# A change to a kernel

A Trainium2 kernel in Tile for eight cores. Each change is traced through the code before it is run; then its result is given, and at the end why.

## The inputs

From the reference program:

~~~python
kernel_name = 'mk_decoder_postln_d1_seqx_r8_6c7853'
~~~

The reference program's inputs, by name, type and shape, before any split over the cores:

~~~text
x: bfloat16 [32, 64, 256]
ctx_512: bfloat16 [32, 64, 64]
L0_attn_Wq: bfloat16 [256, 256]
L0_attn_bq: bfloat16 [256]
L0_attn_Wk: bfloat16 [256, 256]
L0_attn_bk: bfloat16 [256]
L0_attn_Wv: bfloat16 [256, 256]
L0_attn_bv: bfloat16 [256]
L0_attn_Wo: bfloat16 [256, 256]
L0_attn_bo: bfloat16 [256]
L0_attn_alibi_slopes: bfloat16 [16]
L0_ffn_gate_w: bfloat16 [64, 256]
L0_ffn_w_gate_up: bfloat16 [64, 352, 256]
L0_ffn_w_down: bfloat16 [64, 256, 176]
L0_ffn_ws_gate_up: bfloat16 [704, 256]
L0_ffn_ws_down: bfloat16 [256, 352]
~~~

## The kernel

This version passes the check below.

~~~python
import numpy as np
import concourse.bass as bass
from concourse import mybir
from concourse.kernels.custom_comms import mesh
BF = mybir.dt.bfloat16
F16 = mybir.dt.float16
F32 = mybir.dt.float32
ALU = mybir.AluOpType
AF = mybir.ActivationFunctionType
AX = mybir.AxisListType
C = 64
NEG = -30000.0
def input_shard_spec():
    ax = ("core_a", "core_b", "hbm")
    return {
        "x": (ax, None, None),
        "ctx_512": (ax, None, None),
        "L0_ffn_w_gate_up": (ax, None, None),
        "L0_ffn_w_down": (ax, None, None),
    }
def bc(ap, axis, n):
    u = ap.unsqueeze(axis)
    shape = list(u.shape)
    shape[axis] = n
    return u.broadcast_to(shape)
def np_bf16(a):
    import ml_dtypes
    return np.asarray(a, dtype=np.float32).astype(ml_dtypes.bfloat16)
def kernel(tc, ins, outs):
    nc = tc.nc
    G = [list(range(8))]
    V, S, PL, PE = nc.vector, nc.scalar, nc.gpsimd, nc.tensor
    p = np.arange(128)
    ident_np = np.eye(128)
    tri_np = (p[:, None] < p[None, :]).astype(np.float32)
    causal_np = np.where((p[:, None] % 64) >= np.arange(64)[None, :], 0.0, NEG).astype(np.float16)
    kmask_np = (p[:, None] // 8 % 4 == np.arange(4)[None, :]).astype(np.float32)
    words = np.concatenate([
        np_bf16(ident_np).view(np.uint16), np_bf16(tri_np).view(np.uint16),
        causal_np.view(np.uint16), kmask_np.view(np.uint16).reshape(128, 8)], 1)
    import ml_dtypes
    ctab = nc.inline_tensor(np.ascontiguousarray(words).view(ml_dtypes.bfloat16), name="ctab")
    aug = np.zeros((3, 2, 4, 4, 32), np.float32)
    aug[2, 0, :, :, 17] = 1.0
    aug[1, 1, :, :, 16] = 1.0
    pos = np.tile(np.arange(64), 4)
    posr_np = np.stack([np.ones(256), pos, -pos])
    rtab = nc.inline_tensor(np_bf16(np.concatenate([aug.reshape(3, 1024), posr_np], 1)), name="rtab")
    sel_np = (np.arange(64)[:, None, None] % 32 == np.arange(8)[None, :, None]) * np.ones((64, 8, 64))
    stab = nc.inline_tensor(np_bf16(sel_np.reshape(64, 512)), name="stab")
    with tc.sbuf_pool(name="sb", bufs=1) as sb, tc.sbuf_pool(name="wk", bufs=2) as wk, \
            tc.psum_pool(name="ps", bufs=6) as ps, tc.psum_pool(name="pa", bufs=1) as pa:
        def T(shape, dt, name, tag=None):
            return sb.tile(shape, dt, name=name, tag=tag or name)
        def PS(shape, dt, name):
            return ps.tile(shape, dt, name=name, tag="ps")
        def zero(eng, ap):
            eng.memset(ap, 0.0)
        xflat = ins["x"][:].rearrange("b s d -> (b s) d")
        dum = T([128, 8], F32, "dum")
        augt = T([128, 2, 4, 128], BF, "augt")
        posr = T([128, 256], BF, "posr")
        WqP = T([128, 2, 2, 512], BF, "WqP", tag="QT")
        V.memset(augt[:].rearrange("p a g c -> p (a g c)").bitcast(F32), 0.0)
        V.memset(posr[:].bitcast(F32), 0.0)
        V.memset(dum[:], 0.0)
        S.activation(dum[:, 0:1], dum[:, 1:2], AF.Tanh)
        x_tm = T([128, 2, 256], BF, "x_tm")
        nc.scalar.dma_start(out=x_tm[:], in_=xflat.rearrange("(t p) d -> p t d", p=128))
        WT = {n: T([128, 2, 256], BF, n + "T") for n in ("Wq", "Wk", "Wv", "Wo")}
        for n in ("Wq", "Wk", "Wv", "Wo"):
            nc.sync.dma_start_transpose(out=WT[n][:], in_=ins["L0_attn_" + n][:, :])
        ct = T([128, 328], BF, "ct")
        nc.scalar.dma_start(out=ct[:], in_=ctab[:, :])
        ident, tri = ct[:, 0:128], ct[:, 128:256]
        cmt = ct[:, 256:320].bitcast(F16)
        cft = ct[:, 320:328].bitcast(F32)
        nc.scalar.dma_start(out=augt[0:3].rearrange("p a g c -> p (a g c)"), in_=rtab[:, 0:1024])
        nc.scalar.dma_start(out=posr[0:3], in_=rtab[:, 1024:1280])
        bia = T([1, 5, 256], BF, "bia")
        for i, n in enumerate(("bq", "bk", "bv", "bo")):
            PL.dma_start(out=bia[:, i, :], in_=ins["L0_attn_" + n][:].rearrange("(o c) -> o c", o=1))
        PL.dma_start(out=bia[:, 4, 0:16], in_=ins["L0_attn_alibi_slopes"][:].rearrange("(o h) -> o h", o=1))
        ctx_dup = T([128, 4, 64], BF, "ctx_dup")
        cb2 = ins["ctx_512"][:].rearrange("b s d -> s b d")
        PL.dma_start(out=ctx_dup[0:64], in_=cb2)
        PL.dma_start(out=ctx_dup[64:128], in_=cb2)
        sel = T([64, 8, 64], BF, "sel")
        PL.dma_start(out=sel[:], in_=stab[:, :].rearrange("p (h k) -> p h k", h=8))
        gT = T([128, 2, 64], BF, "gT")
        nc.sync.dma_start_transpose(out=gT[:], in_=ins["L0_ffn_gate_w"][:, :])
        wsT = T([128, 2, 704], BF, "wsT")
        nc.sync.dma_start_transpose(out=wsT[:], in_=ins["L0_ffn_ws_gate_up"][:, :])
        wgT = T([128, 2, 2816], BF, "wgT")
        nc.sync.dma_start_transpose(out=wgT[:], in_=ins["L0_ffn_w_gate_up"][:].rearrange("e f h -> (e f) h"))
        wd_flat = ins["L0_ffn_w_down"][:].rearrange("e h f -> (e h f)")
        wd_rows = ins["L0_ffn_w_down"][:].rearrange("e h f -> (e h) f")
        wsd = T([128, 3, 256], BF, "wsd")
        for m, c0 in enumerate((0, 128, 224)):
            nc.sync.dma_start_transpose(out=wsd[:, m:m + 1, :], in_=ins["L0_ffn_ws_down"][:, c0:c0 + 128])
        wd1 = T([128, 1, 2048], BF, "wd1")
        nc.sync.dma_start_transpose(out=wd1[:], in_=wd_rows[:, 0:128])
        wd2e = T([128, 1, 1792], BF, "wd2e")
        nc.sync.dma_start_transpose(
            out=wd2e[:], in_=wd_flat[112:112 + 1792 * 176].rearrange("(r f) -> r f", f=176)[:, 0:128])
        wd2o = T([128, 1, 2048], BF, "wd2o")
        nc.sync.dma_start_transpose(out=wd2o[:], in_=wd_rows[:, 48:176])
        engs = mybir.EngineType
        with tc.manual_schedule(engines={engs.PE, engs.Activation, engs.DVE, engs.Pool}):
            zero(V, WqP[:].rearrange("p w k c -> p (w k c)").bitcast(F32))
            V_bd = T([128, 4, 8, 34], BF, "V_bd")
            zero(PL, V_bd[:].rearrange("p b m c -> p (b m c)").bitcast(F32))
            bvt = T([128, 2, 256], BF, "bvt")
            zero(PL, bvt[:].rearrange("p a c -> p (a c)").bitcast(F32))
            ctx_bd = T([128, 4, 8, 18], BF, "ctx_bd")
            zero(PL, ctx_bd[:].rearrange("p b m c -> p (b m c)").bitcast(F32))
            for tl, c in ((V_bd, 32), (ctx_bd, 16)):
                PL.memset(tl[0:64, :, :, c:c + 1], 1.0)
                PL.memset(tl[64:128, :, :, c + 1:c + 2], 1.0)
            mhalf = T([128, 2], F32, "mhalf")
            PL.memset(mhalf[:], -0.5)
            onesm = T([128, 128], BF, "onesm")
            PL.memset(onesm[:], 1.0)
            lg = T([128, 2, 66], F32, "lg")
            SENT = -3.0e38
            PL.memset(lg[:, :, 64:66], SENT)
            a16 = lambda i: augt[0:1, i].rearrange("p g (i c) -> p i g c", i=4)
            qkT = [T([128, 4, 256], BF, f"qkT{w}") for w in range(2)]
            xT = T([128, 2, 256], BF, "xT")
            xTp = PS([128, 2, 256], BF, "xTp")
            for t in range(2):
                for kt in range(2):
                    PE.transpose(xTp[:, kt, t * 128:(t + 1) * 128], x_tm[:, t, kt * 128:(kt + 1) * 128], ident)
            V.tensor_copy(xT[:], xTp[:])
            for w, n in enumerate(("Wq", "Wk")):
                for kt in range(2):
                    V.tensor_copy(
                        WqP[:, w, kt, :].rearrange("p (g i c) -> p g i c", g=4, i=4)[:, :, :, 0:16],
                        WT[n][:, kt, :].rearrange("p (i g c) -> p g i c", i=4, g=4))
                V.tensor_copy(a16(w)[:, :, :, 0:16], bia[:, w, :].rearrange("p (i g c) -> p i g c", i=4, g=4))
                V.tensor_copy(a16(w)[:, :, :, 16 + w], bia[:, 4, 0:16].rearrange("p (i g) -> p i g", i=4))
            V.tensor_copy(bvt[0:1], bia[:, 2:4, :])
            for w, n in enumerate(("Wq", "Wk")):
                for half in range(2):
                    pq = PS([128, 2, 256], F32, "pq")
                    for gg in range(2):
                        g = half * 2 + gg
                        for kt in range(2):
                            PE.matmul(pq[:, gg, :], lhsT=WqP[:, w, kt, g * 128:(g + 1) * 128], rhs=xT[:, kt, :],
                                      start=(kt == 0), stop=False)
                        PE.matmul(pq[:, gg, :], lhsT=augt[:, w, g, :], rhs=posr[:, :], start=False, stop=True)
                    if half == 0:
                        V.tensor_copy(qkT[w][:, 0:2, :], pq[:])
                    else:
                        S.copy(qkT[w][:, 2:4, :], pq[:])
            qT, kT = qkT
            Sb = [PS([128, 2, 4, 64], F32, f"S{i}") for i in range(4)]
            th = T([128, 2, 16, 64], F16, "th", tag="A0")
            for t in range(2):
                for g in range(4):
                    for bb in range(2):
                        b = 2 * t + bb
                        for i in range(4):
                            PE.matmul(Sb[i][bb * 64:bb * 64 + 64, t, g, :],
                                      lhsT=qT[32 * i:32 * i + 18, g, b * 64:(b + 1) * 64],
                                      rhs=kT[32 * i:32 * i + 18, g, b * 64:(b + 1) * 64],
                                      start=True, stop=True, skip_group_check=True)
                for i in range(4):
                    S.activation(th[:, t, 4 * i:4 * i + 4, :], Sb[i][:, t], AF.Tanh, scale=1.0 / 120.0)
            ctx_rep = T([128, 2, 8, 4, 8], BF, "ctx_rep")
            for t in range(2):
                for bb in range(2):
                    PL.tensor_copy(ctx_rep[bb * 64:bb * 64 + 64, t],
                                   bc(ctx_dup[bb * 64:bb * 64 + 64, 2 * t + bb, :].rearrange("p (g d) -> p g d", g=8), 2, 4))
            PL.tensor_copy(ctx_bd[0:64, :, :, 0:8], ctx_dup[0:64].rearrange("p b (g d) -> p b g d", g=8))
            PL.tensor_copy(ctx_bd[64:128, :, :, 8:16], ctx_dup[64:128].rearrange("p b (g d) -> p b g d", g=8))
            pv = PS([128, 4, 128], F32, "pv")
            for b in range(4):
                for h2 in range(2):
                    for kt in range(2):
                        PE.matmul(pv[h2 * 64:h2 * 64 + 64, b, :], lhsT=xT[:, kt, b * 64:(b + 1) * 64],
                                  rhs=WT["Wv"][:, kt, :].rearrange("p (m h c) -> p m h c", m=8, h=2)[:, :, h2, :],
                                  start=(kt == 0), stop=False, skip_group_check=True)
                    PE.matmul(pv[h2 * 64:h2 * 64 + 64, b, :], lhsT=posr[:, 0:64],
                              rhs=bvt[:, 0, :].rearrange("p (m h c) -> p m h c", m=8, h=2)[:, :, h2, :],
                              start=False, stop=True, skip_group_check=True)
            pvv = pv[:].rearrange("p b (m c) -> p b m c", m=8)
            S.copy(V_bd[0:64, :, :, 0:16], pvv[0:64])
            S.copy(V_bd[64:128, :, :, 16:32], pvv[64:128])
            pc = PS([128, 2, 2, 128], BF, "pc")
            for t in range(2):
                for hh in range(2):
                    PE.transpose(pc[:, t, hh, :], ctx_rep[:, t].rearrange("p g r d -> p (g r d)")[:, hh * 128:(hh + 1) * 128], ident)
            ctxT = T([128, 2, 2, 128], BF, "ctxT")
            S.copy(ctxT[:], pc[:])
            km = T([128, 2, 2, 4, 128], BF, "km")
            def make_km():
                for h in range(4):
                    V.tensor_scalar(km[:, :, :, h].rearrange("p t h c -> p (t h) c"),
                                    ctxT[:].rearrange("p t h c -> p (t h) c"), cft[:, h:h + 1], None, op0=ALU.mult)
            thm = T([128, 2, 16, 64], F16, "thm", tag="A1")
            mf = T([128, 2, 16, 32], F16, "mf")
            mx = T([128, 2, 16], F32, "mx")
            ths = T([128, 2, 16, 64], F16, "ths", tag="A2")
            Pm = T([128, 2, 16, 64], BF, "Pm", tag="A3")
            oTs = T([128, 2, 256], BF, "oTs")
            x1 = T([128, 2, 256], F32, "x1")
            x1b = T([128, 2, 256], BF, "x1b")
            x1T = T([128, 2, 256], BF, "x1T")
            r2 = T([128, 2, 256], F32, "r2")
            x2 = T([128, 2, 256], F32, "x2")
            x2b = T([128, 2, 256], BF, "x2b")
            x2l = T([128, 2, 256], BF, "x2l")
            x2T = T([128, 2, 256], BF, "x2T")
            t8 = T([128, 2, 8], F32, "t8")
            nm = T([128, 2], F32, "nm")
            ex = T([128, 2, 64], F32, "ex")
            Z = T([128, 2], F32, "Z")
            rep = T([128, 2, 66], F32, "rep")
            mask = T([128, 2, 64], BF, "mask")
            PL.memset(t8[:, :, :], SENT)
            iot = T([128, 2, C, 8], BF, "iot")
            PL.iota(iot[:], pattern=[[0, 2], [1, C], [0, 8]], base=1, channel_multiplier=0, allow_small_or_imprecise_dtypes=True)
            def ln_stats(r, nm_, t):
                st = T([128, 6], F32, f"{nm_}st{t}")
                mv = T([128, 2], F32, f"{nm_}mv{t}")
                ve = T([128, 1], F32, f"{nm_}ve{t}")
                rstd = T([128, 1], F32, f"{nm_}rstd{t}")
                V.bn_stats(st[:], r)
                V.bn_aggr(mv[:], st[:])
                V.tensor_scalar(ve[:], mv[:, 1:2], 1e-5, None, op0=ALU.add)
                PL.tensor_tensor(rstd[:], ve[:], mhalf[:, 0:1], op=ALU.pow)
                return mv, rstd
            def ln_apply(r, st, nm_, t, out_bf, out_f32=None):
                mv, rstd = st
                V.tensor_scalar(out_bf, r, mv[:, 0:1], rstd[:], op0=ALU.subtract, op1=ALU.mult)
                if out_f32 is not None:
                    nb = T([128, 1], F32, f"{nm_}nb{t}")
                    V.scalar_tensor_tensor(nb[:], mv[:, 0:1], -1.0, rstd[:], op0=ALU.mult, op1=ALU.mult)
                    S.activation(out_f32, r, AF.Identity, bias=nb[:], scale=rstd[:])
            nmxs = [T([128, 4, 32], BF, f"nmx{t}") for t in range(2)]
            for t in range(2):
                zero(PL, nmxs[t][:].rearrange("p i c -> p (i c)").bitcast(F32))
            def chain(t):
                V.tensor_tensor(thm[:, t], th[:, t], bc(cmt, 1, 16), op=ALU.add)
                V.tensor_tensor(mf[:, t], thm[:, t, :, 0:32], thm[:, t, :, 32:64], op=ALU.max)
                V.tensor_tensor(mf[:, t, :, 0:16], mf[:, t, :, 0:16], mf[:, t, :, 16:32], op=ALU.max)
                V.tensor_reduce(mx[:, t], mf[:, t, :, 0:16], axis=AX.X, op=ALU.max)
                V.tensor_tensor(ths[:, t], thm[:, t], bc(mx[:, t], 2, 64), op=ALU.subtract)
                S.activation(Pm[:, t], ths[:, t], AF.Exp, scale=30.0)
                yield
                pt = PS([128, 8, 128], BF, "pt")
                for m in range(8):
                    PE.transpose(pt[:, m, :], Pm[:, t, 2 * m:2 * m + 2, :].rearrange("p h k -> p (h k)"), ident)
                PT = wk.tile([128, 8, 128], BF, name="PT", tag="PT")
                V.tensor_copy(PT[:], pt[:])
                yield
                po = PS([128, 8, 34], F32, "po")
                for m in range(8):
                    for bb in range(2):
                        PE.matmul(po[bb * 64:bb * 64 + 64, m, :], lhsT=PT[:, m, bb * 64:bb * 64 + 64],
                                  rhs=V_bd[:, 2 * t + bb, m, :], start=True, stop=True, skip_group_check=True)
                rs = wk.tile([128, 8, 2], F32, name="rs", tag="rs")
                V.reciprocal(rs[:], po[:, :, 32:34])
                ob = wk.tile([128, 256], BF, name="ob", tag="ob")
                V.tensor_tensor(ob[:].rearrange("p (m h d) -> p m h d", m=8, h=2),
                                po[:, :, 0:32].rearrange("p m (h d) -> p m h d", h=2), bc(rs[:], 3, 16), op=ALU.mult)
                yield
                wo = PS([128, 256], F32, "wo")
                PE.matmul(wo[:], lhsT=ident, rhs=x_tm[:, t], start=True, stop=False)
                PE.matmul(wo[:], lhsT=posr[:, 0:128], rhs=bvt[:, 1, :], start=False, stop=False)
                pot = PS([128, 2, 128], BF, "pot")
                for kt in range(2):
                    PE.transpose(pot[:, kt, :], ob[:, kt * 128:(kt + 1) * 128], ident)
                V.tensor_copy(oTs[:, :, t * 128:(t + 1) * 128], pot[:])
                yield
                for kt in range(2):
                    PE.matmul(wo[:], lhsT=oTs[:, kt, t * 128:(t + 1) * 128], rhs=WT["Wo"][:, kt, :],
                              start=False, stop=(kt == 1))
                st = ln_stats(wo[:], "l1", t)
                yield
                ln_apply(wo[:], st, "l1", t, x1b[:, t], x1[:, t])
                x1Tp = PS([128, 2, 128], BF, "x1Tp")
                for hh in range(2):
                    PE.transpose(x1Tp[:, hh, :], x1b[:, t, hh * 128:(hh + 1) * 128], ident)
                V.tensor_copy(x1T[:, :, t * 128:(t + 1) * 128], x1Tp[:])
                yield
                nmx = nmxs[t]
                Px = T([128, 32, 64], BF, f"Px{t}", tag=f"Y{t}")
                pss = []
                for i in range(4):
                    if t == 1 and i >= 2:
                        pp = pa.tile([128, 2, 4, 64], F32, name=f"pss{t}{i}", tag=f"acc{i - 2}")
                    else:
                        pp = PS([128, 2, 4, 64], F32, "pss")
                    pss.append(pp)
                for hh in range(2):
                    for bb in range(2):
                        for i in range(4):
                            PE.matmul(pss[i][bb * 64:bb * 64 + 64, hh],
                                      lhsT=x1T[32 * i:32 * i + 32, hh, t * 128 + bb * 64:t * 128 + bb * 64 + 64],
                                      rhs=km[32 * i:32 * i + 32, t, hh, :, bb * 64:bb * 64 + 64],
                                      start=(hh == 0), stop=False, skip_group_check=True)
                PXT = T([128, 16, 128], BF, f"PXT{t}", tag=f"Y{2 + t}")
                flat = [p_[:].rearrange("p h r k -> p (h r) k") for p_ in pss]
                for hf in range(2):
                    for i in (2 * hf, 2 * hf + 1):
                        V.tensor_reduce(nmx[:, i, 0:8], flat[i], axis=AX.X, op=ALU.max, negate=True)
                    pnm = PS([64, 128], BF, "pnm")
                    PE.transpose(pnm[:], nmx[:, 2 * hf:2 * hf + 2, :].rearrange("p i c -> p (i c)"), ident)
                    yield
                    nmT = T([64, 128], BF, f"nmT{t}{hf}")
                    V.tensor_copy(nmT[:], pnm[:])
                    for i2 in range(2):
                        PE.matmul(flat[2 * hf + i2], lhsT=nmT[32 * i2:32 * i2 + 8, :], rhs=sel[32 * i2:32 * i2 + 8],
                                  start=False, stop=True, skip_group_check=True)
                    for i in (2 * hf, 2 * hf + 1):
                        S.activation(Px[:, i * 8:i * 8 + 8], flat[i], AF.Exp, scale=float(1.0 / np.sqrt(8.0)))
                yield
                for hf in range(2):
                    pt = PS([128, 8, 128], BF, "ptx")
                    for m in range(8):
                        PE.transpose(pt[:, m, :], Px[:, 16 * hf + 2 * m:16 * hf + 2 * m + 2, :].rearrange("p h k -> p (h k)"), ident)
                    if hf == 0:
                        V.tensor_copy(PXT[:, 8 * hf:8 * hf + 8], pt[:])
                    else:
                        S.copy(PXT[:, 8 * hf:8 * hf + 8], pt[:])
                    yield
                pox = PS([128, 16, 18], F32, "pox")
                for m in range(16):
                    i, hh, rp = m // 4, m // 2 % 2, m % 2
                    for bb in range(2):
                        PE.matmul(pox[bb * 64:bb * 64 + 64, hh * 8 + i * 2 + rp, :], lhsT=PXT[:, m, bb * 64:bb * 64 + 64],
                                  rhs=ctx_bd[:, 2 * t + bb, hh * 4 + i, :], start=True, stop=True, skip_group_check=True)
                rx = wk.tile([128, 16, 2], F32, name="rx", tag="rx")
                V.reciprocal(rx[:], pox[:, :, 16:18])
                xo = wk.tile([128, 256], F32, name="xo", tag="xo")
                V.tensor_tensor(xo[:].rearrange("p (m h d) -> p m h d", m=16, h=2),
                                pox[:, :, 0:16].rearrange("p m (h d) -> p m h d", h=2), bc(rx[:], 3, 8), op=ALU.mult)
                V.tensor_tensor(r2[:, t], xo[:], x1[:, t], op=ALU.add)
                st = ln_stats(r2[:, t], "l2", t)
                yield
                ln_apply(r2[:, t], st, "l2", t, x2b[:, t], x2[:, t])
                x2Tp = PS([128, 2, 128], BF, "x2Tp")
                for hh in range(2):
                    PE.transpose(x2Tp[:, hh, :], x2b[:, t, hh * 128:(hh + 1) * 128], ident)
                V.tensor_copy(x2T[:, :, t * 128:(t + 1) * 128], x2Tp[:])
                yield
                plg = PS([128, 64], F32, "plg")
                for hh in range(2):
                    PE.matmul(plg[:], lhsT=x2T[:, hh, t * 128:(t + 1) * 128], rhs=gT[:, hh, :], start=(hh == 0), stop=(hh == 1))
                V.tensor_copy(lg[:, t, 0:64], plg[:])
                t8r = T([128, 8], F32, f"t8r{t}")
                V.max(t8r[:], lg[:, t, 0:64])
                V.tensor_copy(t8[:, t, 0:6], t8r[:, 0:6])
                V.match_replace(rep[:, t, :], in_to_replace=t8[:, t, :], in_values=lg[:, t, :], imm_value=3.0e38)
                V.tensor_scalar(mask[:, t], rep[:, t, 0:64], 3.0e38, None, op0=ALU.is_equal)
                V.tensor_scalar(nm[:, t:t + 1], t8r[:, 0:1], -1.0, None, op0=ALU.mult)
                S.activation(ex[:, t, :], lg[:, t, 0:64], AF.Exp, bias=nm[:, t:t + 1], accum_out=Z[:, t:t + 1])
                yield
            pgs = {}
            def shared_up(t):
                for m, c0 in enumerate((0, 128, 224)):
                    if t == 0:
                        pgs[m] = PS([128, 2, 256], F32, "pgs")
                    for gu in range(2):
                        for hh in range(2):
                            PE.matmul(pgs[m][:, gu, t * 128:(t + 1) * 128], lhsT=wsT[:, hh, gu * 352 + c0:gu * 352 + c0 + 128],
                                      rhs=x2T[:, hh, t * 128:(t + 1) * 128], start=(hh == 0), stop=(hh == 1))
            chains = [chain(0), chain(1)]
            def step(t):
                next(chains[t], None)
            NSTEP = 14
            step(0)
            step(1)
            make_km()
            step(0)
            for k in range(2, NSTEP):
                step(0)
                if k == NSTEP - 1:
                    shared_up(0)
                step(1)
                if k == 7:
                    zero(PL, wsd[0:32, 2, :].bitcast(F32))
                    for ap in (wd2e[0:16, 0, :], wd2e[64:128, 0, :], wd2o[0:64, 0, :], wd2o[64:80, 0, :]):
                        zero(PL, ap.bitcast(F32))
            step(1)
            shared_up(1)
            for t in range(2):
                for _ in chains[t]:
                    raise AssertionError("chain not finished")
            S.activation(dum[:, 2:3], ex[:, 1, 0:1], AF.Silu)
            em = T([128, 2, 64], F32, "em")
            SS = T([128, 2], F32, "SS")
            den = T([128, 2], F32, "den")
            wgt = T([128, 2, 4, 2, 8], BF, "wgt")
            rank = T([128, 2, 4, 2, 8], BF, "rank")
            prk = PS([128, 2, 64], F32, "prk")
            PE.matmul(prk[:, 0, :], lhsT=tri, rhs=mask[:, 0, :], start=True, stop=True)
            PE.matmul(prk[:, 1, :], lhsT=tri, rhs=mask[:, 1, :], start=True, stop=False)
            PE.matmul(prk[:, 1, :], lhsT=onesm[:, :], rhs=mask[:, 0, :], start=False, stop=True)
            jes = lambda ap: ap.rearrange("p (s j e) -> p j e s", s=8, j=4)
            for t in range(2):
                V.scalar_tensor_tensor(rank[:, t], jes(prk[:, t]), 1.0, jes(mask[:, t]), op0=ALU.add, op1=ALU.mult)
            P = T([128, 2, 4, 2, C, 8], BF, "P")
            xsend = [T([128, 8, 2, 128], BF, f"xsend{j}", tag=f"XS{j}") for j in range(4)]
            xrecv = [T([128, 8, 2, 128], BF, f"xrecv{j}", tag=f"A{j}") for j in range(4)]
            ysend = [T([128, 8, 256], BF, f"ysend{j}", tag=f"XS{j}") for j in range(4)]
            yrecv = [T([128, 8, 256], BF, f"yrecv{j}", tag=f"Y{j}") for j in range(4)]
            sact = T([128, 3, 256], BF, "sact")
            QT = T([128, 2, 4, 8, 128], BF, "QT")
            acc = {}
            def make_p(j):
                for t in range(2):
                    V.tensor_tensor(P[:, t, j], iot[:], bc(rank[:, t, j], 2, C), op=ALU.is_equal)
            def dispatch(j):
                for hf in range(2):
                    for hh in range(2):
                        pd = PS([128, 4, 2, 64], F32, "pd")
                        for t in range(2):
                            PE.matmul(pd[:], lhsT=x2b[:, t, hh * 128:(hh + 1) * 128],
                                      rhs=P[:, t, j].rearrange("p e c s -> p s e c")[:, hf * 4:hf * 4 + 4],
                                      start=(t == 0), stop=(t == 1))
                        dst = xsend[j][:, hf * 4:hf * 4 + 4, hh, :]
                        src = pd[:].rearrange("p s e c -> p s (e c)")
                        if hh == 0 and hf == 0:
                            V.tensor_copy(dst, src)
                        else:
                            S.copy(dst, src)
                mesh.tile_mesh_alltoall_device(tc, xrecv[j][:].rearrange("p r h c -> p r (h c)"),
                                               xsend[j][:].rearrange("p r h c -> p r (h c)"),
                                               "R p S f -> S p R f", replica_groups=G, stream=f"x{j}")
            def shared_act():
                for m in range(3):
                    ssil = wk.tile([128, 256], BF, name="ssil", tag="ob")
                    S.activation(ssil[:], pgs[m][:, 0, :], AF.Silu)
                    V.tensor_tensor(sact[:, m, :], pgs[m][:, 1, :], ssil[:], op=ALU.mult)
            def shared_down():
                for t in range(2):
                    acc[t] = pa.tile([128, 256], F32, name=f"acc{t}", tag=f"acc{t}")
                    for m in range(3):
                        PE.matmul(acc[t][:], lhsT=sact[:, m, t * 128:(t + 1) * 128], rhs=wsd[:, m, :], start=(m == 0), stop=False,
                                  skip_group_check=True)
                    for r in (x2b, x2l):
                        PE.matmul(acc[t][:], lhsT=ident, rhs=r[:, t], start=False, stop=False, skip_group_check=True)
            Qs = {}
            def make_q(j):
                for t in range(2):
                    Q = wk.tile([128, 128, 8], BF, name="Q", tag="Q")
                    V.tensor_tensor(Q[:].rearrange("p (e c) s -> p e c s", e=2), P[:, t, j], bc(wgt[:, t, j], 2, C), op=ALU.mult)
                    Qs[t] = Q
            def make_qt(j):
                for t in range(2):
                    pq = PS([128, 8, 128], BF, "pqt")
                    for R in range(8):
                        PE.transpose(pq[:, R, :], Qs[t][:, :, R], ident)
                    S.copy(QT[:, t, j], pq[:])
                if j < 3:
                    make_q(j + 1)
            def combine(t, j):
                for R in range(8):
                    PE.matmul(acc[t][:], lhsT=QT[:, t, j, R, :], rhs=yrecv[j][:, R, :], start=False,
                              stop=(j == 3 and R == 7), skip_group_check=True)
            acts = {j: {} for j in range(4)}
            def glu(gu, tag):
                sg = wk.tile([128, 8, C], BF, name="sg", tag="sg")
                a = wk.tile([128, 8, C], BF, name=tag, tag=tag)
                S.activation(sg[:], gu[0][:], AF.Silu)
                V.tensor_tensor(a[:], gu[1][:], sg[:], op=ALU.mult)
                return a
            def up_rem(j):
                gu = []
                for k in range(2):
                    pg = PS([128, 8, C], F32, f"pr{k}")
                    for hh in range(2):
                        for e2 in range(2):
                            c0 = (2 * j + e2) * 352 + k * 176 + 112
                            PE.matmul(pg[e2 * 64:e2 * 64 + 64], lhsT=wgT[:, hh, c0:c0 + 64],
                                      rhs=xrecv[j][:, :, hh, e2 * 64:(e2 + 1) * 64], start=(hh == 0), stop=(hh == 1))
                    gu.append(pg)
                acts[j]["r"] = glu(gu, "a2")
            def up_main(j):
                for e2 in range(2):
                    e = 2 * j + e2
                    gu = []
                    for k in range(2):
                        pg = PS([128, 8, C], F32, f"pg{k}")
                        for hh in range(2):
                            PE.matmul(pg[:], lhsT=wgT[:, hh, e * 352 + k * 176:e * 352 + k * 176 + 128],
                                      rhs=xrecv[j][:, :, hh, e2 * 64:(e2 + 1) * 64], start=(hh == 0), stop=(hh == 1))
                        gu.append(pg)
                    acts[j][e2] = glu(gu, f"a1{e2}")
            def down(j):
                for rp in range(4):
                    py = PS([128, 2, 256], F32, "py")
                    for r2_ in range(2):
                        r = rp * 2 + r2_
                        for e2 in range(2):
                            e = 2 * j + e2
                            PE.matmul(py[e2 * 64:e2 * 64 + 64, r2_, :], lhsT=acts[j][e2][:, r, :], rhs=wd1[:, 0, e * 256:(e + 1) * 256],
                                      start=True, stop=False, skip_group_check=True)
                        for e2 in range(2):
                            e = 2 * j + e2
                            w2 = wd2e if e2 == 0 else wd2o
                            PE.matmul(py[e2 * 64:e2 * 64 + 64, r2_, :], lhsT=acts[j]["r"][:, r, :], rhs=w2[:, 0, e * 256:(e + 1) * 256],
                                      start=False, stop=True, skip_group_check=True)
                    if rp % 2 == 0:
                        V.tensor_copy(ysend[j][:, rp * 2:rp * 2 + 2, :], py[:])
                    else:
                        S.copy(ysend[j][:, rp * 2:rp * 2 + 2, :], py[:])
                mesh.tile_mesh_alltoall_device(tc, yrecv[j][:], ysend[j][:], "R p S f -> S p R f", replica_groups=G, stream=f"y{j}")
            o = outs[0][:].rearrange("b s d -> (b s) d").rearrange("(r t p) d -> t p r d", p=128, t=2)
            of = T([128, 2, 256], BF, "of")
            def finish(t):
                st = ln_stats(acc[t][:], "l3", t)
                ln_apply(acc[t][:], st, "l3", t, of[:, t])
                every = T([128, 8, 256], BF, f"every{t}")
                for p0 in (0, 64):
                    mesh.tile_mesh_allgather_device(tc, every[p0:p0 + 64], of[p0:p0 + 64, t], "R p f -> S p R f",
                                                    replica_groups=G, stream=f"o{t}{p0}")
                    (nc.sync if p0 == 0 else nc.scalar).dma_start(out=o[t][p0:p0 + 64], in_=every[p0:p0 + 64])
            make_p(0)
            for t in range(2):
                PL.tensor_tensor(x2l[:, t], x2[:, t], x2b[:, t], op=ALU.subtract)
            make_p(1)
            dispatch(0)
            make_p(2)
            dispatch(1)
            make_p(3)
            dispatch(2)
            V.tensor_tensor(em[:], ex[:], mask[:], op=ALU.mult)
            V.tensor_reduce(SS[:], em[:], axis=AX.X, op=ALU.add)
            V.scalar_tensor_tensor(den[:], Z[:], 1e-20, SS[:], op0=ALU.mult, op1=ALU.add)
            V.reciprocal(den[:], den[:])
            for t in range(2):
                V.tensor_scalar(wgt[:, t], jes(em[:, t]), den[:, t:t + 1], None, op0=ALU.mult)
            dispatch(3)
            make_q(0)
            shared_act()
            up_rem(0)
            up_main(0)
            shared_down()
            up_rem(1)
            up_main(1)
            make_qt(0)
            down(0)
            up_rem(2)
            up_main(2)
            make_qt(1)
            down(1)
            up_rem(3)
            up_main(3)
            make_qt(2)
            combine(0, 0)
            down(2)
            make_qt(3)
            down(3)
            for t, j in ((1, 0), (0, 1), (0, 2), (1, 1), (0, 3), (1, 2), (1, 3)):
                combine(t, j)
                if j == 3:
                    finish(t)
~~~

## The check

Each version is built for the chip and then run in the instruction-level simulator with its race detector on. The run must end, and the outputs must be finite and agree with the reference within bounds. A version can fail by a data race, a semaphore race, a deadlock, NaN or inf, wrong values, a read of memory that it has not written, or a refusal by the build. The simulator fills memory that was never written with NaN and refuses most reads of bytes that still belong to an earlier tile. Tile gives a tile its slot at its first write; tiles of one tag take their slots in the order in which the code first writes them, while other ready work may be reordered; a deadlock over slots is found when the kernel is built. The race detector takes semaphore waits and drains, with what follows from them, as order. Queue order serves between TensorE's matmuls and transposes, except in the row-tile case below; on another engine it does not order a compute instruction's write after an earlier compute instruction's read, whatever the distance. It also counts as data races, when nothing orders them, two engines on one PSUM bank and 32-partition quadrant, reads included; two matmuls from different row tiles of one tiling mode into one bank and quadrant; and two Pool instructions in which different Q7 cores both read or both write the same 16 partitions, the cores being counted from each operand's start partition. A wait on an engine's compute instruction covers its earlier compute instructions. Most reads of SBUF or PSUM bytes last written under another tensor's name are refused, padding included.

## Change 1, to the kernel above

~~~diff
--- before.py
+++ after.py
@@ -9,6 +9,7 @@
 AF = mybir.ActivationFunctionType
 AX = mybir.AxisListType
 C = 64
+CAP = 64
 NEG = -30000.0
 def input_shard_spec():
     ax = ("core_a", "core_b", "hbm")
@@ -35,17 +36,18 @@
     tri_np = (p[:, None] < p[None, :]).astype(np.float32)
     causal_np = np.where((p[:, None] % 64) >= np.arange(64)[None, :], 0.0, NEG).astype(np.float16)
     kmask_np = (p[:, None] // 8 % 4 == np.arange(4)[None, :]).astype(np.float32)
-    words = np.concatenate([
-        np_bf16(ident_np).view(np.uint16), np_bf16(tri_np).view(np.uint16),
-        causal_np.view(np.uint16), kmask_np.view(np.uint16).reshape(128, 8)], 1)
-    import ml_dtypes
-    ctab = nc.inline_tensor(np.ascontiguousarray(words).view(ml_dtypes.bfloat16), name="ctab")
-    aug = np.zeros((3, 2, 4, 4, 32), np.float32)
+    pos = np.tile(np.arange(64), 4)
+    posr_np = np.zeros((128, 256))
+    posr_np[0], posr_np[1], posr_np[2] = 1.0, pos, -pos
+    aug = np.zeros((128, 2, 4, 4, 32), np.float32)
     aug[2, 0, :, :, 17] = 1.0
     aug[1, 1, :, :, 16] = 1.0
-    pos = np.tile(np.arange(64), 4)
-    posr_np = np.stack([np.ones(256), pos, -pos])
-    rtab = nc.inline_tensor(np_bf16(np.concatenate([aug.reshape(3, 1024), posr_np], 1)), name="rtab")
+    import ml_dtypes
+    words = np.concatenate([
+        np_bf16(ident_np).view(np.uint16), np_bf16(tri_np).view(np.uint16), causal_np.view(np.uint16),
+        np_bf16(posr_np).view(np.uint16), kmask_np.view(np.uint16).reshape(128, 8)], 1)
+    ctab = nc.inline_tensor(np.ascontiguousarray(words).view(ml_dtypes.bfloat16), name="ctab")
+    rtab = nc.inline_tensor(np_bf16(aug.reshape(128, 1024)), name="rtab")
     sel_np = (np.arange(64)[:, None, None] % 32 == np.arange(8)[None, :, None]) * np.ones((64, 8, 64))
     stab = nc.inline_tensor(np_bf16(sel_np.reshape(64, 512)), name="stab")
     with tc.sbuf_pool(name="sb", bufs=1) as sb, tc.sbuf_pool(name="wk", bufs=2) as wk, \
@@ -59,24 +61,21 @@
         xflat = ins["x"][:].rearrange("b s d -> (b s) d")
         dum = T([128, 8], F32, "dum")
         augt = T([128, 2, 4, 128], BF, "augt")
-        posr = T([128, 256], BF, "posr")
         WqP = T([128, 2, 2, 512], BF, "WqP", tag="QT")
-        V.memset(augt[:].rearrange("p a g c -> p (a g c)").bitcast(F32), 0.0)
-        V.memset(posr[:].bitcast(F32), 0.0)
         V.memset(dum[:], 0.0)
-        S.activation(dum[:, 0:1], dum[:, 1:2], AF.Tanh)
         x_tm = T([128, 2, 256], BF, "x_tm")
         nc.scalar.dma_start(out=x_tm[:], in_=xflat.rearrange("(t p) d -> p t d", p=128))
         WT = {n: T([128, 2, 256], BF, n + "T") for n in ("Wq", "Wk", "Wv", "Wo")}
         for n in ("Wq", "Wk", "Wv", "Wo"):
             nc.sync.dma_start_transpose(out=WT[n][:], in_=ins["L0_attn_" + n][:, :])
-        ct = T([128, 328], BF, "ct")
+        ct = T([128, 584], BF, "ct")
         nc.scalar.dma_start(out=ct[:], in_=ctab[:, :])
         ident, tri = ct[:, 0:128], ct[:, 128:256]
         cmt = ct[:, 256:320].bitcast(F16)
-        cft = ct[:, 320:328].bitcast(F32)
-        nc.scalar.dma_start(out=augt[0:3].rearrange("p a g c -> p (a g c)"), in_=rtab[:, 0:1024])
-        nc.scalar.dma_start(out=posr[0:3], in_=rtab[:, 1024:1280])
+        posr = ct[:, 320:576]
+        cft = ct[:, 576:584].bitcast(F32)
+        nc.scalar.dma_start(out=augt[:].rearrange("p a g c -> p (a g c)"), in_=rtab[:, :])
+        S.activation(dum[:, 0:1], dum[:, 1:2], AF.Tanh)
         bia = T([1, 5, 256], BF, "bia")
         for i, n in enumerate(("bq", "bk", "bv", "bo")):
             PL.dma_start(out=bia[:, i, :], in_=ins["L0_attn_" + n][:].rearrange("(o c) -> o c", o=1))
@@ -148,7 +147,7 @@
                         for kt in range(2):
                             PE.matmul(pq[:, gg, :], lhsT=WqP[:, w, kt, g * 128:(g + 1) * 128], rhs=xT[:, kt, :],
                                       start=(kt == 0), stop=False)
-                        PE.matmul(pq[:, gg, :], lhsT=augt[:, w, g, :], rhs=posr[:, :], start=False, stop=True)
+                        PE.matmul(pq[:, gg, :], lhsT=augt[:, w, g, :], rhs=posr, start=False, stop=True)
                     if half == 0:
                         V.tensor_copy(qkT[w][:, 0:2, :], pq[:])
                     else:
@@ -402,6 +401,14 @@
             jes = lambda ap: ap.rearrange("p (s j e) -> p j e s", s=8, j=4)
             for t in range(2):
                 V.scalar_tensor_tensor(rank[:, t], jes(prk[:, t]), 1.0, jes(mask[:, t]), op0=ALU.add, op1=ALU.mult)
+            pcn = PS([128, 64], F32, "pcn")
+            for t in range(2):
+                PE.matmul(pcn[:], lhsT=onesm[:, :], rhs=mask[:, t, :], start=(t == 0), stop=(t == 1))
+            cnt = T([1, 64], BF, "cnt")
+            S.copy(cnt[:], pcn[0:1, :])
+            cnts = T([1, 8, 64], BF, "cnts")
+            mxc = T([1, 1], F32, "mxc")
+            mxi = T([1, 1], mybir.dt.int32, "mxi")
             P = T([128, 2, 4, 2, C, 8], BF, "P")
             xsend = [T([128, 8, 2, 128], BF, f"xsend{j}", tag=f"XS{j}") for j in range(4)]
             xrecv = [T([128, 8, 2, 128], BF, f"xrecv{j}", tag=f"A{j}") for j in range(4)]
@@ -410,9 +417,9 @@
             sact = T([128, 3, 256], BF, "sact")
             QT = T([128, 2, 4, 8, 128], BF, "QT")
             acc = {}
-            def make_p(j):
+            def make_p(j, rk):
                 for t in range(2):
-                    V.tensor_tensor(P[:, t, j], iot[:], bc(rank[:, t, j], 2, C), op=ALU.is_equal)
+                    V.tensor_tensor(P[:, t, j], iot[:], bc(rk[:, t, j], 2, C), op=ALU.is_equal)
             def dispatch(j):
                 for hf in range(2):
                     for hh in range(2):
@@ -455,12 +462,10 @@
                     for R in range(8):
                         PE.transpose(pq[:, R, :], Qs[t][:, :, R], ident)
                     S.copy(QT[:, t, j], pq[:])
-                if j < 3:
-                    make_q(j + 1)
-            def combine(t, j):
+            def combine(t, j, last=False):
                 for R in range(8):
                     PE.matmul(acc[t][:], lhsT=QT[:, t, j, R, :], rhs=yrecv[j][:, R, :], start=False,
-                              stop=(j == 3 and R == 7), skip_group_check=True)
+                              stop=(last and R == 7), skip_group_check=True)
             acts = {j: {} for j in range(4)}
             def glu(gu, tag):
                 sg = wk.tile([128, 8, C], BF, name="sg", tag="sg")
@@ -511,22 +516,22 @@
                 mesh.tile_mesh_alltoall_device(tc, yrecv[j][:], ysend[j][:], "R p S f -> S p R f", replica_groups=G, stream=f"y{j}")
             o = outs[0][:].rearrange("b s d -> (b s) d").rearrange("(r t p) d -> t p r d", p=128, t=2)
             of = T([128, 2, 256], BF, "of")
+            every = [T([128, 8, 256], BF, f"every{t}") for t in range(2)]
             def finish(t):
                 st = ln_stats(acc[t][:], "l3", t)
                 ln_apply(acc[t][:], st, "l3", t, of[:, t])
-                every = T([128, 8, 256], BF, f"every{t}")
-                for p0 in (0, 64):
-                    mesh.tile_mesh_allgather_device(tc, every[p0:p0 + 64], of[p0:p0 + 64, t], "R p f -> S p R f",
+                for p0, n in (((0, 128),) if t == 0 else ((0, 64), (64, 64))):
+                    mesh.tile_mesh_allgather_device(tc, every[t][p0:p0 + n], of[p0:p0 + n, t], "R p f -> S p R f",
                                                     replica_groups=G, stream=f"o{t}{p0}")
-                    (nc.sync if p0 == 0 else nc.scalar).dma_start(out=o[t][p0:p0 + 64], in_=every[p0:p0 + 64])
-            make_p(0)
+                    (nc.sync if p0 == 0 else nc.scalar).dma_start(out=o[t][p0:p0 + n], in_=every[t][p0:p0 + n])
+            make_p(0, rank)
             for t in range(2):
                 PL.tensor_tensor(x2l[:, t], x2[:, t], x2b[:, t], op=ALU.subtract)
-            make_p(1)
+            make_p(1, rank)
             dispatch(0)
-            make_p(2)
+            make_p(2, rank)
             dispatch(1)
-            make_p(3)
+            make_p(3, rank)
             dispatch(2)
             V.tensor_tensor(em[:], ex[:], mask[:], op=ALU.mult)
             V.tensor_reduce(SS[:], em[:], axis=AX.X, op=ALU.add)
@@ -536,6 +541,7 @@
                 V.tensor_scalar(wgt[:, t], jes(em[:, t]), den[:, t:t + 1], None, op0=ALU.mult)
             dispatch(3)
             make_q(0)
+            mesh.tile_mesh_allgather_device(tc, cnts[:], cnt[:], "R p f -> S p R f", replica_groups=G, stream="n")
             shared_act()
             up_rem(0)
             up_main(0)
@@ -543,19 +549,46 @@
             up_rem(1)
             up_main(1)
             make_qt(0)
+            make_q(1)
             down(0)
             up_rem(2)
             up_main(2)
             make_qt(1)
+            make_q(2)
             down(1)
             up_rem(3)
             up_main(3)
             make_qt(2)
+            make_q(3)
+            V.tensor_reduce(mxc[:], cnts[:].rearrange("p r e -> p (r e)"), axis=AX.X, op=ALU.max)
+            V.tensor_copy(mxi[:], mxc[:])
             combine(0, 0)
             down(2)
             make_qt(3)
             down(3)
             for t, j in ((1, 0), (0, 1), (0, 2), (1, 1), (0, 3), (1, 2), (1, 3)):
-                combine(t, j)
+                combine(t, j, j == 3)
                 if j == 3:
                     finish(t)
+            load = nc.values_load(mxi[0:1, 0:1], min_val=0, max_val=256)
+            rank2 = T([128, 2, 4, 2, 8], BF, "rank2")
+            def extra(n):
+                V.tensor_scalar(rank2[:].rearrange("p t j e s -> p (t j e s)"), rank[:].rearrange("p t j e s -> p (t j e s)"),
+                                -float(CAP * n), None, op0=ALU.add)
+                for j in range(4):
+                    make_p(j, rank2)
+                    dispatch(j)
+                    make_q(j)
+                    make_qt(j)
+                    up_rem(j)
+                    up_main(j)
+                    down(j)
+                    for t in range(2):
+                        combine(t, j, j == 3)
+                for t in range(2):
+                    finish(t)
+                if (n + 1) * CAP < 256:
+                    with tc.If(load > (n + 1) * CAP):
+                        extra(n + 1)
+            with tc.If(load > CAP):
+                extra(1)
~~~

### Trace

1. Hunks in diff order.
 - `CAP = 64` is a new constant equal to `C`.
 - The tables: `posr` moves into `ctab`, which has 584 columns; `rtab` becomes [128, 1024] and carries the zero rows.
 - Loads: the memsets of `augt` and `posr` go; `ct` grows to [128, 584]; one DMA fills all of `augt`; the warm-up Tanh moves later.
 - The projection matmul takes `rhs=posr`, now an access pattern.
 - New `pcn` (PSUM tag `ps`), `cnt`, `cnts`, `mxc`, `mxi`.
 - `make_p` takes the rank tile; `make_qt` no longer calls `make_q`; `combine` takes `last`.
 - `every` is created outside `finish`; t=0 gathers 128 partitions in one call.
 - The body gathers counts on stream `n`, calls `make_q(1..3)` explicitly and reduces the counts.
 - The tail adds `values_load`, `rank2`, and a recursive `extra(n)` under `tc.If`, which touches `xsend`, `xrecv`, `ysend`, `yrecv`, `QT`, `acc`, `of` and `every` again.

2. Does the table keep its columns? The widths are ident 128, tri 128, causal 64, posr 256, kmask 8, so the offsets are 0, 128, 256, 320, 576 and the end is 584. `posr = ct[:, 320:576]` and `cft = ct[:, 576:584].bitcast(F32)` match. Byte 1152 for `cft` is a multiple of 4, as the fp32 view needs. Rows 3 to 127 of `posr_np` are zero, which replaces the memset. The offsets agree.

3. Who writes `augt` before its first read? `nc.scalar.dma_start(out=augt[:]...` covers 2·4·128 = 1024 elements on 128 partitions. `aug.reshape(128, 1024)` has 2·4·4·32 = 1024 columns. The writes of `a16(w)` to row 0 follow in the code and overlap that DMA, so Tile tracks a write after a write. `aug[2,0,...,17]` and `aug[1,1,...,16]` are unchanged. The removed memsets leave no byte unwritten. `dum` is still zeroed before its Tanh.

4. Are the counts right and legal? `pcn` sums `onesm.T @ mask` over t=0 (start) and t=1 (stop), which gives the number of local tokens per expert, at most 256. Integers to 256 are exact in bf16, so `S.copy(cnt[:], pcn[0:1, :])` loses nothing. `cnts` is [1, 8, 64]; the maximum runs over 512 values into fp32 `mxc`, then int32 `mxi`. Every core gathers the same 512 counts, so all cores would take the same branch. `pcn` takes one of six `ps` slots; three are held by `pgs` until `shared_act`, which leaves three for `prk`, `pcn` and the later `pd` tiles, and `pcn` is freed by the copy. That closes.

5. Does the `make_q` split keep the order? Previously `make_qt(j)` ended with `make_q(j + 1)` for j<3. Now the body writes `make_qt(0)`, `make_q(1)`, and so on to `make_q(3)`. `Qs` is read by `make_qt(j)` before `make_q(j+1)` replaces it. The sequence is unchanged.

6. Does `finish` cover the same output? For t=0 the range is (0,128); for t=1 it is (0,64) and (64,64). Both `every` tiles existed before at 4096 bytes per partition each. SBUF growth is small: cnt 128, cnts 1024, rank2 256 bytes, mxc and mxi 4 each. No sum is needed.

7. Is `extra`'s rank arithmetic meaningful? `rank2 = rank - 64n`; ranks 65 to 128 become 1 to 64 and match `iot`, while unselected entries (rank 0) become -64 and match nothing. All are small integers, exact in bf16. `C` and `CAP` are equal. Python recursion runs n=1, 2, 3 and stops at (3+1)·64 = 256. All three bodies are traced at build time, whatever the counts turn out to be.

8. What do those traced bodies do to slots? The declarations are `xsend = [T(..., tag=f"XS{j}")` and `ysend = [T(..., tag=f"XS{j}")`, in pool `sb` with `bufs=1`. Each pair therefore shares one slot of 4096 bytes per partition. Before the change, the life for j=0 was: `dispatch(0)` writes `xsend[0]`, the all-to-all reads it, its last access is over, and `down(0)` first writes `ysend[0]`. The slot passes on once.

9. The same pair after the change, j=0:
 - `dispatch(0)` in the body writes `xsend[0]`, which takes slot XS0.
 - `down(0)` in the body runs `V.tensor_copy(ysend[j][:, rp * 2:...` with rp=0. This is the first write of `ysend[0]`, so it needs XS0.
 - `extra(1)` runs `dispatch(0)`, whose `V.tensor_copy(dst, src)` has `dst = xsend[j][...]`: the same tile object, not a new `T(...)`.
 - `extra(2)` and `extra(3)` do so again.
 
 The release of a tile depends on all of its accessors. The accessors of `xsend[0]` now include writes and the all-to-all inside `extra(1)`, `extra(2)` and `extra(3)`.

10. Can the scheduler run those accessors first, so the slot frees? `extra`'s `dispatch(0)` comes after `down(0)` on DVE, and the block is inside `tc.manual_schedule(engines={...DVE...})`. Even with free order there is a data chain. The accesses in `extra(1)` sit under `tc.If(load > CAP)`, a discrete unit that also holds `down(0)` writing `ysend[0]` and `combine`, which adds to `acc[t]` after the body's combines. Those combines read `yrecv[0]`, which the body's all-to-all fills from `ysend[0]`. So `ysend[0]` waits for XS0, XS0 waits for the last access of `xsend[0]`, and that access waits behind `ysend[0]`. The cycle closes, and it holds for j=1, 2, 3 in the same way.

11. Do other tags form such a cycle? Tags A0 to A3 pass from `th`, `thm`, `ths`, `Pm` to `xrecv`; the earlier tiles are never touched in `extra`. Y0 to Y3 pass from `Px`/`PXT` to `yrecv`; likewise. `QT` follows `WqP`, and `acc` follows `pss`; both pass on one way. Tiles made through `wk.tile` and `PS` inside `extra` are new objects at each call. Only XS alternates between two live names.

12. What about the values if the slots did not block? `combine(..., j == 3)` adds onto `acc[t]` with `start=False`, where the bits remain set, so accumulation would continue. `finish` would rewrite the outputs. The reused mesh streams inside `tc.If` are code not printed, so nothing is claimed about them.

13. Weighing. The table move, the counts and the reordering close. The slot cycle over XS0 to XS3 does not depend on the inputs, because the conditional bodies are traced regardless, and slot deadlocks are found at the build. That is met before any simulated value, so the forecast is a deadlock. A lesser possibility is that the builder reports the reuse as another refusal.

Verdict before the run: it deadlocks (chance of passing: 7 in 100).

### Result

The version deadlocked.

~~~text
concourse.bass_interp.DeadlockException: Deadlock detected!
Tile ysend0_811 (needed by I-1065, InstTensorCopy from kernel.py::513) is waiting for a slot of tag 'XS0' of pool 'sb' (bufs=1); all of that tag's slots are held by xsend0_803.
Tile pg0_1117 (needed by I-1118, InstMatmult from kernel.py::494) is waiting for a slot of tag 'ps' of pool 'ps' (bufs=6); all of that tag's slots are held by pr0_1103, pr1_1108, py_1056, py_1066, py_1076, py_1086.
If the tiles on a line above must be live at the same time, raise bufs= for their tag or give some of them another tag.
Core 0, ins I-1085, InstTensorCopy from kernel.py::513 deadlocked waiting for instruction I-1065, InstTensorCopy from kernel.py::513 to start in instruction I-1085
Core 0, ins I-1095, InstTensorCopy from kernel.py::515 deadlocked waiting for instruction I-1075, InstTensorCopy from kernel.py::515 to start in instruction I-1095
Core 0, ins I-1101, InstRemoteDMABroadcastHostgenTriggerAnt from custom_comms/mesh.py::144 deadlocked waiting for instruction I-1085, InstTensorCopy from kernel.py::513 to complete in instruction I-1101
Core 0, ins I-1101, InstRemoteDMABroadcastHostgenTriggerAnt from custom_comms/mesh.py::144 deadlocked waiting for instruction I-1065, InstTensorCopy from kernel.py::513 to complete in instruction I-1101
Core 0, ins I-1101, InstRemoteDMABroadcastHostgenTriggerAnt from custom_comms/mesh.py::144 deadlocked waiting for instruction I-1095, InstTensorCopy from kernel.py::515 to complete in instruction I-1101
Core 0, ins I-1101, InstRemoteDMABroadcastHostgenTriggerAnt from custom_comms/mesh.py::144 deadlocked waiting for instruction I-1075, InstTensorCopy from kernel.py::515 to complete in instruction I-1101
Core 0, ins I-1102, InstRemoteWaitInc from custom_comms/mesh.py::156 deadlocked waiting for instruction I-1101, InstRemoteDMABroadcastHostgenTriggerAnt from custom_comms/mesh.py::144 to complete in instruction I-1102
[cut]
~~~

## Trying a fix

Steps 9 and 10 found it: ysend0_811, needed by I-1065 in the body's `down(0)`, waits for tag XS0, held by xsend0_803, which `extra` writes again. The `ps` line follows from it: the py tiles cannot be copied out. The same slip sits on XS1 to XS3.

~~~diff
--- before.py
+++ after.py
@@ -413,5 +413,5 @@
             xsend = [T([128, 8, 2, 128], BF, f"xsend{j}", tag=f"XS{j}") for j in range(4)]
             xrecv = [T([128, 8, 2, 128], BF, f"xrecv{j}", tag=f"A{j}") for j in range(4)]
-            ysend = [T([128, 8, 256], BF, f"ysend{j}", tag=f"XS{j}") for j in range(4)]
+            ysend = [T([128, 8, 256], BF, f"ysend{j}", tag=("km", "qkT0", "qkT1", "ysend3")[j]) for j in range(4)]
             yrecv = [T([128, 8, 256], BF, f"yrecv{j}", tag=f"Y{j}") for j in range(4)]
             sact = T([128, 3, 256], BF, "sact")
~~~

Each `xsend` now keeps its slot alone. `km` and both `qkT` tiles are last read in the chains or scores, before any `down`, and `extra` never touches them, so those slots pass one way. The two 2048-byte `qkT` slots double and `ysend3` adds 4096: 8192 bytes more per partition, about 201000 of about 212800 by a rough sum. The main risk is the repeated streams inside `tc.If`, which the deadlock may have hidden. Chance of passing: 62 in 100.

The patched version passed the check.

The pass confirms that the `XS` slots were the fault, and that the tail and its repeated streams build. The patch cures it by parting the two names; it adds no waits on `xsend`. It costs 8192 bytes more per partition; a tag of its own for every `ysend` would cost 16384. The run does not show whether any count passed 64, so `extra`'s values are not proven, and the patched version was not run on a chip.

## Why change 1 failed

A tile is released only after all its accessors, and with `bufs=1` another name of its tag can be first written only after that release. Both follow from how Tile allots slots. Before the change each `xsend[j]` had its last use, its all-to-all, before `down(j)`, and no later code named it, so each slot passed on once.

On a chip. The build stops while the instructions are being ordered, so no program exists and nothing reaches a chip.

The trace in hindsight. Steps 8 to 10 decided it, and they hold. Step 12 left the reused mesh streams open because their code is not printed; the patched version still reuses them in `extra`, so that doubt did not fail the check. The second accumulation onto `acc` and the second `finish`, also in step 12, remain too, but the result does not say whether the simulated inputs reached them.

To carry over. When code is added that uses an existing tile again, list the other tiles of its tag: with `bufs=1`, a tile that is read or written again after another name of that tag is first written can never release its slot in time if that later access has to wait behind that first write, by data, by a fixed engine order or inside a `tc.If` unit.
